# PSUM bank assignment and PE/DVE ordering for scores and chunk states in the attention stage

A Trainium2 kernel in raw Bass, reviewed for correctness before it was run.

## The reference

~~~python
import numpy as np
import jax
import jax.numpy as jnp
def _softmax(x, axis=-1):
    return jax.nn.softmax(x, axis=axis)
def _gelu(x):
    return jax.nn.gelu(x, approximate=True)
def _silu(x):
    return jax.nn.silu(x)
def _sigmoid(x):
    return jax.nn.sigmoid(x)
def _layernorm(x, axis=-1, eps=1e-05):
    m = jnp.mean(x, axis=axis, keepdims=True)
    v = jnp.var(x, axis=axis, keepdims=True)
    return (x - m) / jnp.sqrt(v + eps)
def _scatter_add(tgt, idx, src, axis=0):
    return tgt.at[idx].add(src)
def _segment_sum(src, seg, n):
    return jax.ops.segment_sum(src, seg, n)
kernel_name = 'mk_macaron_d1_jaxref_r8_a5b7fc'
def setup_inputs(seed: int=0):
    np.random.seed(seed)
    _w = jnp.asarray
    def _L0_attn_setup():
        import jax, jax.numpy as jnp
        import numpy as np
        from jax import lax
        B, N, D = (4, 512, 256)
        E = 128
        H = D // E
        CHUNK = 64
        EPS = 1e-06
        def rmsnorm(x, w):
            var = jnp.mean(jnp.square(x), axis=-1, keepdims=True)
            return x * lax.rsqrt(var + EPS) * w
        def chunked_gla(q, v, log_f):
            b, n, h, e = q.shape
            nc = n // CHUNK
            k = 1.0 - jnp.exp(log_f)
            def to_chunks(t):
                return t.reshape(b, nc, CHUNK, h, e).transpose(1, 0, 2, 3, 4)
            qs, ks_, vs, lfs = map(to_chunks, (q, k, v, log_f))
            A = jnp.cumsum(lfs, axis=2)
            mask = jnp.tril(jnp.ones((CHUNK, CHUNK), dtype=bool))
            def step(S, xs):
                qc, kc, vc, Ac = xs
                q_dec = qc * jnp.exp(Ac)
                k_dec = kc * jnp.exp(-Ac)
                scores = jnp.einsum('bthe,bshe->bhts', q_dec, k_dec)
                scores = jnp.where(mask[None, None], scores, 0.0)
                o_intra = jnp.einsum('bhts,bshe->bthe', scores, vc)
                o_inter = jnp.einsum('bthe,bhef->bthf', q_dec, S)
                A_last = Ac[:, -1]
                k_rem = kc * jnp.exp(A_last[:, None] - Ac)
                S_new = jnp.exp(A_last)[..., None] * S + jnp.einsum('bthe,bthf->bhef', k_rem, vc)
                return (S_new, o_intra + o_inter)
            S0 = jnp.zeros((b, h, e, e), dtype=q.dtype)
            _, o = lax.scan(step, S0, (qs, ks_, vs, A))
            return o.transpose(1, 0, 2, 3, 4).reshape(b, n, h, e)
        key = jax.random.key(seed)
        ks = jax.random.split(key, 6)
        std = 0.02
        x = jax.random.normal(ks[0], (B, N, D), dtype=jnp.float32)
        Wq = jax.random.normal(ks[1], (D, D), dtype=jnp.float32) * std
        Wk = jax.random.normal(ks[2], (D, D), dtype=jnp.float32) * std
        Wv = jax.random.normal(ks[3], (D, D), dtype=jnp.float32) * std
        Wo = jax.random.normal(ks[4], (D, D), dtype=jnp.float32) * std
        norm_w = jnp.ones((D,), dtype=jnp.float32)
        return {'x': x, 'Wq': Wq, 'Wk': Wk, 'Wv': Wv, 'Wo': Wo, 'norm_w': norm_w}
    _L0_attn_in = _L0_attn_setup()
    def _L0_ffn_setup():
        import jax, jax.numpy as jnp
        import numpy as np
        TOP_K = 4
        def _silu_and_mul(gu):
            g, u = jnp.split(gu, 2, axis=-1)
            return jax.nn.silu(g) * u
        key = jax.random.key(seed)
        ks = jax.random.split(key, 7)
        H, E, I, Is = (256, 16, 176, 704)
        s = 0.02
        return {'hidden_states': jax.random.normal(ks[0], (4, 128, H), dtype=jnp.float32), 'gate_w': jax.random.normal(ks[1], (E, H), dtype=jnp.float32) * s, 'sgate_w': jax.random.normal(ks[2], (1, H), dtype=jnp.float32) * s, 'w13': jax.random.normal(ks[3], (E, 2 * I, H), dtype=jnp.float32) * s, 'w2': jax.random.normal(ks[4], (E, H, I), dtype=jnp.float32) * s, 'shared_gate_up_w': jax.random.normal(ks[5], (2 * Is, H), dtype=jnp.float32) * s, 'shared_down_w': jax.random.normal(ks[6], (H, Is), dtype=jnp.float32) * s}
    _L0_ffn_in = _L0_ffn_setup()
    _d = {'L0_attn_x': _L0_attn_in['x'], 'L0_attn_Wq': _L0_attn_in['Wq'], 'L0_attn_Wk': _L0_attn_in['Wk'], 'L0_attn_Wv': _L0_attn_in['Wv'], 'L0_attn_Wo': _L0_attn_in['Wo'], 'L0_attn_norm_w': _L0_attn_in['norm_w'], 'L0_ffn_gate_w': _L0_ffn_in['gate_w'], 'L0_ffn_sgate_w': _L0_ffn_in['sgate_w'], 'L0_ffn_w13': _L0_ffn_in['w13'], 'L0_ffn_w2': _L0_ffn_in['w2'], 'L0_ffn_shared_gate_up_w': _L0_ffn_in['shared_gate_up_w'], 'L0_ffn_shared_down_w': _L0_ffn_in['shared_down_w']}
    _x0 = _d['L0_attn_x']
    _d['L0_attn_x'] = jax.random.normal(jax.random.fold_in(jax.random.key(seed), 1), (1, 1024, 256), dtype=_x0.dtype)
    del _x0
    return _d
def reference(L0_attn_x, L0_attn_Wq, L0_attn_Wk, L0_attn_Wv, L0_attn_Wo, L0_attn_norm_w, L0_ffn_gate_w, L0_ffn_sgate_w, L0_ffn_w13, L0_ffn_w2, L0_ffn_shared_gate_up_w, L0_ffn_shared_down_w):
    def _L0_attn_ref(x, Wq, Wk, Wv, Wo, norm_w):
        import jax, jax.numpy as jnp
        import numpy as np
        from jax import lax
        B, N, D = (4, 512, 256)
        E = 128
        H = D // E
        CHUNK = 64
        EPS = 1e-06
        def rmsnorm(x, w):
            var = jnp.mean(jnp.square(x), axis=-1, keepdims=True)
            return x * lax.rsqrt(var + EPS) * w
        def chunked_gla(q, v, log_f):
            b, n, h, e = q.shape
            nc = n // CHUNK
            k = 1.0 - jnp.exp(log_f)
            def to_chunks(t):
                return t.reshape(b, nc, CHUNK, h, e).transpose(1, 0, 2, 3, 4)
            qs, ks_, vs, lfs = map(to_chunks, (q, k, v, log_f))
            A = jnp.cumsum(lfs, axis=2)
            mask = jnp.tril(jnp.ones((CHUNK, CHUNK), dtype=bool))
            def step(S, xs):
                qc, kc, vc, Ac = xs
                q_dec = qc * jnp.exp(Ac)
                k_dec = kc * jnp.exp(-Ac)
                scores = jnp.einsum('bthe,bshe->bhts', q_dec, k_dec)
                scores = jnp.where(mask[None, None], scores, 0.0)
                o_intra = jnp.einsum('bhts,bshe->bthe', scores, vc)
                o_inter = jnp.einsum('bthe,bhef->bthf', q_dec, S)
                A_last = Ac[:, -1]
                k_rem = kc * jnp.exp(A_last[:, None] - Ac)
                S_new = jnp.exp(A_last)[..., None] * S + jnp.einsum('bthe,bthf->bhef', k_rem, vc)
                return (S_new, o_intra + o_inter)
            S0 = jnp.zeros((b, h, e, e), dtype=q.dtype)
            _, o = lax.scan(step, S0, (qs, ks_, vs, A))
            return o.transpose(1, 0, 2, 3, 4).reshape(b, n, h, e)
        b, n, d = x.shape
        q = jax.nn.silu(x @ Wq.T)
        f = jax.nn.sigmoid(x @ Wk.T)
        log_f = jax.nn.log_sigmoid(f)
        v = x @ Wv.T
        q, v, log_f = (t.reshape(b, n, H, E) for t in (q, v, log_f))
        o = chunked_gla(q, v, log_f)
        o = o.reshape(b, n, d)
        o = rmsnorm(o, norm_w)
        return o @ Wo.T
    def _L0_ffn_ref(hidden_states, gate_w, sgate_w, w13, w2, shared_gate_up_w, shared_down_w):
        import jax, jax.numpy as jnp
        import numpy as np
        TOP_K = 4
        def _silu_and_mul(gu):
            g, u = jnp.split(gu, 2, axis=-1)
            return jax.nn.silu(g) * u
        B, S, H = hidden_states.shape
        x = hidden_states.reshape(-1, H)
        E = gate_w.shape[0]
        shared = _silu_and_mul(x @ shared_gate_up_w.T) @ shared_down_w.T
        shared = shared * jax.nn.sigmoid(x @ sgate_w.T)
        router_logits = x @ gate_w.T
        routing_weights = jax.nn.softmax(router_logits.astype(jnp.float32), axis=-1)
        topk_w, topk_ids = jax.lax.top_k(routing_weights, TOP_K)
        def body(acc, ew):
            w13_e, w2_e, e = ew
            coef = jnp.sum(jnp.where(topk_ids == e, topk_w, 0.0), axis=-1)
            h = _silu_and_mul(x @ w13_e.T)
            acc = acc + (h @ w2_e.T).astype(jnp.float32) * coef[:, None]
            return (acc, None)
        init = jnp.zeros((x.shape[0], H), dtype=jnp.float32)
        sparse_out, _ = jax.lax.scan(body, init, (w13, w2, jnp.arange(E)))
        out = shared + sparse_out.astype(x.dtype)
        return out.reshape(B, S, H)
    x = L0_attn_x
    x = x + 0.5 * _L0_ffn_ref(_layernorm(x, axis=-1), L0_ffn_gate_w, L0_ffn_sgate_w, L0_ffn_w13, L0_ffn_w2, L0_ffn_shared_gate_up_w, L0_ffn_shared_down_w)
    x = x + _L0_attn_ref(_layernorm(x, axis=-1), L0_attn_Wq, L0_attn_Wk, L0_attn_Wv, L0_attn_Wo, L0_attn_norm_w)
    x = x + 0.5 * _L0_ffn_ref(_layernorm(x, axis=-1), L0_ffn_gate_w, L0_ffn_sgate_w, L0_ffn_w13, L0_ffn_w2, L0_ffn_shared_gate_up_w, L0_ffn_shared_down_w)
    return x
_drawn_inputs = setup_inputs
def setup_inputs(seed=0):
    import zlib
    import numpy as np
    out = dict(_drawn_inputs(seed))
    spreads = {'L0_attn_norm_w': (1.0, 0.2)}
    factors = {'L0_attn_Wk': 5.016,
     'L0_ffn_gate_w': 8.0,
     'L0_ffn_sgate_w': 8.0,
     'L0_ffn_w13': 8.0,
     'L0_ffn_w2': 8.0,
     'L0_ffn_shared_gate_up_w': 4.254,
     'L0_ffn_shared_down_w': 4.256}
    for name, (base, spread) in spreads.items():
        noise = np.random.default_rng([zlib.crc32(name.encode()), seed]).standard_normal(out[name].shape)
        drawn = base * np.exp(spread * noise) if base else spread * noise
        out[name] = jnp.asarray(drawn.astype(out[name].dtype))
    for name, factor in factors.items():
        out[name] = (out[name] * factor).astype(out[name].dtype)
    return out
~~~

## The kernel before

This version failed with a data race:

~~~text
PsumBankConflict: PSUM bank conflict (core 0): PE WRITE(ps) and the earlier DVE READ(ps) both use PSUM bank 7, partitions 0-31, and nothing orders them: the earlier instruction is DVE instruction #277 and engine PE is only synchronized with DVE instructions through #275. Two engines may not access one 2048-byte PSUM bank within the same 32-partition quadrant at the same time, reads included and whether or not their bytes overlap (here partitions 0-127 on DVE and 0-127 on PE): the bank is one single-ported RAM per partition and the hardware does not arbitrate. On trn2 the NEFF runs to completion and NRT reports TRAINIUM_NC_ERROR_TYPE_PSUM_COLLISION (NRT_EXEC_COMPLETED_WITH_ERR, code 1004), a colliding read can return corrupted data and a colliding Activation or DVE write is mostly dropped; measured for every pairing of a PE write, an Activation read or write and a DVE read or write in one block, clean across quadrants and across banks. Order the two with a semaphore wait, or put them on different banks. (neuron-cc's scheduler fences such pairs, in a pass concourse does not run; Tile serializes the accesses to each PSUM bank.)
[cut]
~~~

~~~python
from contextlib import ExitStack
import numpy as np
import concourse.bass as bass
from concourse import mybir
F32 = mybir.dt.float32
F32R = mybir.dt.float32r
I32 = mybir.dt.int32
ALU = mybir.AluOpType
ACT = mybir.ActivationFunctionType
AX = mybir.AxisListType
P = 128
N = 1024
D = 256
KD = D // P
HALF = 512
NE, TOPK = 16, 4
FE, FS = 176, 704
GRP = 16
NJ = -(-(NE * FE + FS) // P)
NG = NJ * P // GRP
WC = 2 * KD * P + D
NC = NE + 1
NT = N // P
CH = 64
NH = 2
LN_EPS, RMS_EPS = 1e-5, 1e-6
UNITS = 2 * NJ
NM = NJ // 2
C_ONES, C_ID, C_TRI, C_REM, C_CHUNK = 0, 128, 256, 512, 640
C_ALL = 642
def spread(a, axis, n):
    a = a.unsqueeze(axis)
    shape = list(a.shape)
    shape[axis] = n
    return a.broadcast_to(shape)
def macaron(nc, xT, wffn, wgate, wkqv, woT, normw, consts, out):
    ctx = ExitStack()
    def sb(name, shape, dt=F32):
        return ctx.enter_context(nc.sbuf_tensor(name, shape, dt))
    def sem(name):
        return ctx.enter_context(nc.semaphore(name))
    with ctx:
        ps = ctx.enter_context(nc.psum_tensor("ps", [P, 8, HALF], F32))
        coef_dram = nc.dram_tensor("coef_groups", [NG, N], F32, kind="Internal").ap()
        cst = sb("cst", [P, C_ALL])
        X = sb("X", [P, KD, N])
        XN = sb("XN", [P, KD, N])
        XH = sb("XH", [P, KD, N], F32R)
        XL = sb("XL", [P, KD, N], F32R)
        WR = sb("WR", [P, NJ, WC])
        WH = [sb(f"WH{p}", [P, WC], F32R) for p in range(2)]
        WL = [sb(f"WL{p}", [P, WC], F32R) for p in range(2)]
        WG = sb("WG", [P, KD, NC])
        WA = sb("WA", [P, KD, 3 * D])
        WO = sb("WO", [P, NH, D])
        nw = sb("nw", [P, NH])
        eps_ln = sb("eps_ln", [P, 1])
        eps_rms = sb("eps_rms", [P, 1])
        one = sb("one", [P, 1])
        ar = sb("ar", [P, 15 * HALF])
        def area(at, n):
            return ar[:, at:at + n]
        Dv = [sb(f"Dv{h}", [P, KD, HALF]) for h in range(2)]
        Sq = [area(h * 2 * HALF, 2 * HALF).rearrange("p (k n) -> p k n", k=KD) for h in range(2)]
        Lv = [area((4 + h) * HALF, HALF) for h in range(2)]
        Rs = [area((6 + h) * HALF, HALF) for h in range(2)]
        CB = [area(2 * p * HALF, N) for p in range(2)]
        Sg = [area((4 + h) * HALF, HALF) for h in range(2)]
        Tc = [area((6 + h) * HALF, HALF) for h in range(2)]
        Hf = [area((8 + h) * HALF, HALF) for h in range(2)]
        HH = [sb(f"HH{h}", [P, HALF], F32R) for h in range(2)]
        HL = [sb(f"HL{h}", [P, HALF], F32R) for h in range(2)]
        lg = sb("lg", [P, NT, NE])
        pe_ = sb("pe_", [P, NT, NE])
        pr = sb("pr", [P, NT, NE])
        m8 = sb("m8", [P, NT, 8])
        t1 = sb("t1", [P, NT])
        t2 = sb("t2", [P, NT])
        sgt = sb("sgt", [P, NT])
        gt = sb("gt", [P, NT, NE])
        eq = sb("eq", [P, NT, NE])
        cs = [sb(f"cs{i}", [P, NT, 2 * NE]) for i in range(2)]
        cf = sb("cf", [P, NT, NC])
        cT = sb("cT", [NC, N])
        XT = [sb(f"XT{p}", [P, KD, P]) for p in range(2)]
        Ea = area(0, 512)
        Aa = area(512, 512)
        Ra = [area(1024 + 512 * p, 512) for p in range(2)]
        Qa = [area(2048 + 256 * p, 256) for p in range(2)]
        Ga = area(2560, 256)
        La = [area(2816 + 256 * p, 256) for p in range(2)]
        Xa = [area(3328 + 256 * p, 256) for p in range(2)]
        E13 = [area(3840 + 512 * p, 512) for p in range(2)]
        E2 = [area(4864 + 256 * p, 256) for p in range(2)]
        Ka = [area(5376 + 256 * p, 256) for p in range(2)]
        QD = [area(5888 + 256 * p, 256) for p in range(2)]
        KD_ = [area(6400 + 256 * p, 256) for p in range(2)]
        KR = [area(6912 + 256 * p, 256) for p in range(2)]
        QKT = [Dv[0][:, p, :].rearrange("p (i n) -> p i n", i=4) for p in range(2)]
        Va = [Dv[1][:, 0, p * D:(p + 1) * D] for p in range(2)]
        DC = [sb(f"DC{p}", [P, NH, 2]) for p in range(2)]
        SM = [sb(f"SM{p}", [P, NH * P]) for p in range(2)]
        ST = [sb(f"ST{i}", [P, NH, P]) for i in range(4)]
        OT = XN
        ones = cst[:, C_ONES:C_ONES + P]
        ident = cst[:, C_ID:C_ID + P]
        tri = cst[:, C_TRI:C_TRI + P]
        tri2 = cst[:, C_TRI:C_TRI + NH * P].bitcast(I32)
        rem = cst[:, C_REM:C_REM + P]
        chunk = cst[:, C_CHUNK:C_CHUNK + 2]
        s_xin = [sem(f"s_xin{h}") for h in range(2)]
        s_cst, s_wg, s_wa, s_out, s_cg = (sem(n) for n in ("s_cst", "s_wg", "s_wa", "s_out", "s_cg"))
        s_wr = [sem(f"s_wr{p}") for p in range(2)]
        s_cb = [sem(f"s_cb{p}") for p in range(2)]
        s_set = sem("s_set")
        s_mean, s_d, s_sq, s_var, s_ln, s_rs, s_xn, s_xh, s_xl, s_xr = (
            sem(n) for n in "s_mean s_d s_sq s_var s_ln s_rs s_xn s_xh s_xl s_xr".split())
        s_lg, s_lgc, s_ex, s_sgx, s_coef, s_ct, s_cts, s_chain = (
            sem(n) for n in "s_lg s_lgc s_ex s_sgx s_coef s_ct s_cts s_chain".split())
        s_wh, s_wl, s_g, s_u, s_si, s_tc, s_h, s_hh, s_hl, s_l2 = (
            sem(n) for n in "s_wh s_wl s_g s_u s_si s_tc s_h s_hh s_hl s_l2".split())
        (a_xt, a_kq, a_z, a_e, a_v, a_a, a_r, a_q, a_g, a_L, a_ex, a_b, a_e3, a_k, a_qk, a_kr, a_c, a_qkT,
         a_s, a_kv, a_sm, a_s1, a_st, a_o, a_ow, a_wo) = (
            sem("a_" + n) for n in ("xt kq z e v a r q g L ex b e3 k qk kr c qkT s kv sm s1 st o ow wo").split())
        f_sq, f_ss, f_ln, f_r, f_y, f_t = (sem("f_" + n) for n in "sq ss ln r y t".split())
        block = ctx.enter_context(nc.Block())
        def wait(eng, s, v):
            if isinstance(v, int) and v <= 0:
                return
            eng.wait_ge(s, v)
        def half(h):
            return slice(h * HALF, (h + 1) * HALF)
        def kv_bank(h, c):
            return ps[:, 2, h * P:(h + 1) * P] if c == 0 else ps[:, 7, (NH + h) * P:(NH + h + 1) * P]
        def turns(eng, body, last):
            body(0)
            with eng.Fori(1, last) as m:
                body(m)
            body(last)
        @block.sync
        def _(sp):
            def load_w(j, p):
                sp.dma_start(WR[:, bass.ds(j, 1), :], wffn[bass.ds(j, 1), :, :].rearrange("a p n -> p a n")).then_inc(s_wr[p], 16)
            def load_cb(j, p):
                src = coef_dram[bass.ds(j * (P // GRP), P // GRP), :]
                sp.dma_start(CB[p], spread(src, 1, GRP)).then_inc(s_cb[p], 16)
            for h in range(2):
                sp.dma_start(X[:, :, half(h)], xT[:, :, half(h)]).then_inc(s_xin[h], 16)
                if h == 0:
                    sp.dma_start(cst[:, :], consts).then_inc(s_cst, 16)
            sp.dma_start(WG[:, :, :], wgate).then_inc(s_wg, 16)
            load_w(0, 0)
            load_w(1, 1)
            sp.dma_start(WA[:, :, :], wkqv).then_inc(s_wa, 16)
            sp.dma_start(WO[:, :, :], woT).then_inc(s_wa, 16)
            sp.dma_start(nw[:, :], normw).then_inc(s_wa, 16)
            for p in range(2):
                sp.wait_ge(s_wr[p], 16)
                load_w(2 + p, p)
            for f in range(2):
                sp.wait_ge(s_cts, f + 1)
                er = NE * (FE // GRP)
                rows = coef_dram[0:er, :].rearrange("(e r) n -> e r n", r=FE // GRP)
                sp.dma_start(rows, spread(cT[0:NE, :], 1, FE // GRP)).then_inc(s_cg, 16)
                sp.dma_start(coef_dram[er:NG, :].rearrange("(a r) n -> a r n", a=1),
                             spread(cT[NE:NC, :], 1, NG - er)).then_inc(s_cg, 16)
                sp.wait_ge(s_cg, 32 * (f + 1))
                for p in range(2):
                    load_cb(p, p)
                def turn(m, weights):
                    for p in range(2):
                        if weights:
                            sp.wait_ge(s_wr[p], 16 * (m + 2))
                            load_w(2 * m + 4 + p, p)
                        sp.wait_ge(s_tc, UNITS * f + 4 * m + 2 + 2 * p)
                        load_cb(2 * m + 2 + p, p)
                if f == 0:
                    with sp.Fori(0, NM - 2) as m:
                        turn(m, True)
                    turn(NM - 2, False)
                else:
                    with sp.Fori(0, NM - 1) as m:
                        turn(m, False)
            for h in range(2):
                sp.wait_ge(s_xr, 5 + h)
                sp.dma_start(out[:, :, half(h)], X[:, :, half(h)]).then_inc(s_out, 16)
            sp.wait_ge(s_out, 32)
        @block.tensor
        def _(pe):
            def norm_stats(c):
                for h in range(2):
                    if c == 0:
                        if h == 0:
                            pe.wait_ge(s_cst, 16)
                        pe.wait_ge(s_xin[h], 16)
                    else:
                        pe.wait_ge(s_xr, 2 * (c - 1) + h + 1)
                    for k in range(KD):
                        mm = pe.matmul(ps[:, 4 + h, :], ones, X[:, k, half(h)], start=k == 0, stop=k == KD - 1)
                    mm.then_inc(s_mean, 1)
                for h in range(2):
                    pe.wait_ge(s_sq, 2 * c + h + 1)
                    for k in range(KD):
                        mm = pe.matmul(ps[:, 6 + h, :], ones, Sq[h][:, k, :], start=k == 0, stop=k == KD - 1)
                    mm.then_inc(s_var, 1)
            def logits(f):
                if f == 0:
                    pe.wait_ge(s_wg, 16)
                pe.wait_ge(s_xn, 4 * f + 2)
                for t in range(NT):
                    for k in range(KD):
                        mm = pe.matmul(ps[:, 0, t * NC:(t + 1) * NC], XN[:, k, t * P:(t + 1) * P], WG[:, k, :],
                                       start=k == 0, stop=k == KD - 1)
                mm.then_inc(s_lg, 1)
            def turn_coefs(f):
                pe.wait_ge(s_coef, f + 1)
                for t in range(NT):
                    mm = pe.transpose(ps[0:NC, 1 + t // 4, (t % 4) * P:(t % 4 + 1) * P], cf[:, t, :], ident)
                mm.then_inc(s_ct, 1)
            def first(f, u, j, p, h):
                if isinstance(u, int) and u < 2:
                    pe.wait_ge(s_xl, 2 * f + h + 1)
                if h == 0:
                    wait(pe, s_wl, NJ * f + j + 1)
                for what, bank, done, freed in ((0, 4, s_g, s_si), (1, 6, s_u, s_h)):
                    wait(pe, freed, UNITS * f + u - 1)
                    n = 0
                    for w, x in ((WH, XH), (WH, XL), (WL, XH)):
                        for k in range(KD):
                            col = (what * KD + k) * P
                            mm = pe.matmul(ps[:, bank + h, :], w[p][:, col:col + P], x[:, k, half(h)],
                                           start=n == 0, stop=n == 5)
                            n += 1
                    mm.then_inc(done, 1)
            def second(f, u, p, h, start, stop):
                wait(pe, s_hl, UNITS * f + u + 1)
                n = 0
                for w, x in ((WH, HH), (WH, HL), (WL, HH)):
                    for k in range(KD):
                        col = 2 * KD * P + k * P
                        mm = pe.matmul(ps[:, 2 * h + k, :], w[p][:, col:col + P], x[h][:, :],
                                       start=start and n < 2, stop=stop and n >= 4, skip_group_check=True)
                        n += 1
                mm.then_inc(s_l2, 1)
            def ffn(f):
                first(f, 0, 0, 0, 0)
                def turn(m):
                    for k in range(4):
                        k1 = k + 1
                        if not (isinstance(m, int) and m == NM - 1 and k == 3):
                            first(f, 4 * m + k1, 2 * m + k1 // 2, k1 // 2 % 2, k1 % 2)
                        if isinstance(m, int) and m == 0 and k == 0:
                            turn_coefs(f)
                        second(f, 4 * m + k, k // 2, k % 2, isinstance(m, int) and m == 0 and k < 2,
                               isinstance(m, int) and m == NM - 1 and k >= 2)
                turns(pe, turn, NM - 1)
            def attention():
                pe.wait_ge(s_wa, 48)
                def project(t, p):
                    wait(pe, a_xt, t + 1)
                    wait(pe, a_q, t)
                    for k in range(KD):
                        mm = pe.matmul(ps[:, 4, :], XT[p][:, k, :], WA[:, k, 0:2 * D], start=k == 0, stop=k == KD - 1)
                    mm.then_inc(a_kq, 1)
                    wait(pe, a_v, t)
                    for k in range(KD):
                        mm = pe.matmul(ps[:, 5, 0:D], XT[p][:, k, :], WA[:, k, 2 * D:3 * D], start=k == 0, stop=k == KD - 1)
                    mm.then_inc(a_z, 1)
                def sums(t, p):
                    wait(pe, a_L, t + 1)
                    wait(pe, a_e3, t)
                    pe.matmul(ps[:, 6, 0:D], tri, La[p], start=True, stop=True)
                    pe.matmul(ps[:, 6, D:2 * D], rem, La[p], start=True, stop=True)
                    for h in range(NH):
                        mm = pe.matmul(ps[:, 0, 2 * h:2 * h + 2], La[p][:, h * P:(h + 1) * P], chunk, start=True, stop=True)
                    mm.then_inc(a_b, 1)
                def turn_qk(t, p):
                    wait(pe, a_qk, t + 1)
                    wait(pe, a_qkT, t)
                    for i, src in enumerate((QD, KD_)):
                        for h in range(NH):
                            mm = pe.transpose(ps[:, 3, (2 * i + h) * P:(2 * i + h + 1) * P], src[p][:, h * P:(h + 1) * P], ident)
                    mm.then_inc(a_c, 1)
                def scores(t, p):
                    wait(pe, a_qkT, t + 1)
                    wait(pe, a_sm, t)
                    for h in range(NH):
                        mm = pe.matmul(ps[:, 7, h * P:(h + 1) * P], QKT[p][:, 2 + h, :], QKT[p][:, h, :], start=True, stop=True)
                    mm.then_inc(a_s, 1)
                def kv(t, p):
                    wait(pe, a_kr, t + 1)
                    wait(pe, a_v, t + 1)
                    wait(pe, a_st, t)
                    for h in range(NH):
                        for c in range(2):
                            r = slice(c * CH, (c + 1) * CH)
                            mm = pe.matmul(kv_bank(h, c), KR[p][r, h * P:(h + 1) * P],
                                           Va[p][r, h * P:(h + 1) * P], start=True, stop=True)
                    mm.then_inc(a_kv, 1)
                def outputs(t, p):
                    wait(pe, a_sm, t + 1)
                    wait(pe, a_s1, t + 1)
                    wait(pe, a_ow, t)
                    for h in range(NH):
                        pe.matmul(ps[:, 1, h * P:(h + 1) * P], Va[p][:, h * P:(h + 1) * P], SM[p][:, h * P:(h + 1) * P],
                                  start=True, stop=False, skip_group_check=True)
                        for c in range(2):
                            mm = pe.matmul(ps[:, 1, h * P + c * CH:h * P + (c + 1) * CH], ST[2 * p + c][:, h, :],
                                           QKT[p][:, h, c * CH:(c + 1) * CH], start=False, stop=c == 1, skip_group_check=True)
                    mm.then_inc(a_o, 1)
                def step(t, p):
                    project(t, p)
                    first_tile = isinstance(t, int) and t == 0
                    if not first_tile:
                        turn_qk(t - 1, 1 - p)
                        scores(t - 1, 1 - p)
                        kv(t - 1, 1 - p)
                    sums(t, p)
                    if not first_tile:
                        outputs(t - 1, 1 - p)
                def turn(m):
                    for p in range(2):
                        step(2 * m + p, p)
                turn(0)
                with pe.Fori(1, NT // 2) as m:
                    turn(m)
                turn_qk(NT - 1, 1)
                scores(NT - 1, 1)
                kv(NT - 1, 1)
                outputs(NT - 1, 1)
                for h in range(2):
                    pe.wait_ge(f_sq, h + 1)
                    for k in range(NH):
                        mm = pe.matmul(ps[:, 4 + h, :], ones, Sq[h][:, k, :], start=k == 0, stop=k == NH - 1)
                    mm.then_inc(f_ss, 1)
                pe.wait_ge(a_wo, 1)
                for h in range(2):
                    if h == 1:
                        pe.wait_ge(a_st, NT)
                    for d in range(KD):
                        for k in range(NH):
                            mm = pe.matmul(ps[:, (6 if h == 0 else 2) + d, :], WO[:, k, d * P:(d + 1) * P], OT[:, k, half(h)],
                                           start=k == 0, stop=k == NH - 1)
                    mm.then_inc(f_y, 1)
            norm_stats(0)
            logits(0)
            ffn(0)
            norm_stats(1)
            attention()
            norm_stats(2)
            logits(1)
            ffn(1)
        @block.scalar
        def _(act):
            def norm_scale(c):
                for h in range(2):
                    act.wait_ge(s_d, 2 * c + h + 1)
                    act.activation(Sq[h], Dv[h][:, :, :], ACT.Square).then_inc(s_sq, 1)
                for h in range(2):
                    act.wait_ge(s_var, 2 * c + h + 1)
                    act.activation(Lv[h], ps[:, 6 + h, :], ACT.Ln, bias=eps_ln[:, :]).then_inc(s_ln, 1)
                    act.wait_ge(s_ln, 2 * c + h + 1)
                    act.activation(Rs[h], Lv[h], ACT.Exp, scale=-0.5).then_inc(s_rs, 1)
            def split_x(f):
                for h in range(2):
                    act.wait_ge(s_xn, 4 * f + h + 1)
                    act.activation(XH[:, :, half(h)], XN[:, :, half(h)], ACT.Copy).then_inc(s_xh, 1)
            def split_w(f, j, p):
                if f == 0:
                    act.wait_ge(s_wr[p], 16 * (j // 2 + 1) if isinstance(j, int) else 8 * (j - p) + 16)
                wait(act, s_l2, UNITS * f + 2 * j - 2)
                act.activation(WH[p][:, :], WR[:, bass.ds(j, 1), :].rearrange("p a n -> p (a n)"), ACT.Copy).then_inc(s_wh, 1)
            def router(f):
                act.wait_ge(s_lgc, f + 1)
                act.activation(pe_[:, :, :], lg[:, :, :], ACT.Exp).then_inc(s_ex, 1)
                sgate = ps[:, 0, 0:NT * NC].rearrange("p (t c) -> p t c", c=NC)[:, :, NE]
                act.activation(sgt[:, :], sgate, ACT.Exp, scale=-1.0).then_inc(s_sgx, 1)
            def ffn(f):
                def silu(u, h):
                    wait(act, s_g, UNITS * f + u + 1)
                    wait(act, s_tc, UNITS * f + u - 1)
                    act.activation(Sg[h], ps[:, 4 + h, :], ACT.Silu).then_inc(s_si, 1)
                def high(u, h):
                    wait(act, s_h, UNITS * f + u + 1)
                    wait(act, s_l2, UNITS * f + u - 1)
                    act.activation(HH[h][:, :], Hf[h], ACT.Copy).then_inc(s_hh, 1)
                def turn(m):
                    for k in range(4):
                        silu(4 * m + k, k % 2)
                        if isinstance(m, int) and m == 0 and k == 0:
                            act.wait_ge(s_ct, f + 1)
                            act.activation(cT[:, :], ps[0:NC, 1:3, :], ACT.Copy).then_inc(s_cts, 1)
                        high(4 * m + k, k % 2)
                        if k == 0 and not (isinstance(m, int) and m == 0):
                            split_w(f, 2 * m + 1, 1)
                        if k == 2 and not (isinstance(m, int) and m == NM - 1):
                            split_w(f, 2 * m + 2, 0)
                turns(act, turn, NM - 1)
            def attention():
                def gates(t, p):
                    wait(act, a_kq, t + 1)
                    wait(act, a_a, t)
                    act.activation(Ea, ps[:, 4, :], ACT.Exp, scale=-1.0).then_inc(a_e, 1)
                    wait(act, a_z, t + 1)
                    wait(act, a_o, t - 1)
                    act.activation(Va[p], ps[:, 5, 0:D], ACT.Copy).then_inc(a_v, 1)
                def logs(t, p):
                    wait(act, a_r, t + 1)
                    act.activation(Ga, Ra[p][:, 0:D], ACT.Exp, scale=-1.0).then_inc(a_g, 1)
                    wait(act, a_g, t + 1)
                    wait(act, a_b, t - 1)
                    act.activation(La[p], Ga, ACT.Ln, bias=one[:, :]).then_inc(a_L, 1)
                    wait(act, a_L, t + 1)
                    wait(act, a_k, t - 1)
                    act.activation(Xa[p], La[p], ACT.Exp, scale=-1.0).then_inc(a_ex, 1)
                def decays(t, p):
                    wait(act, a_b, t + 1)
                    wait(act, a_qk, t - 1)
                    wait(act, a_kr, t - 1)
                    wait(act, a_st, t - 1)
                    act.activation(E2[p], ps[:, 6, 0:D], ACT.Exp)
                    act.activation(E13[p], ps[:, 6, :], ACT.Exp, scale=-1.0)
                    act.activation(DC[p][:, :, :], ps[:, 0, 0:4].rearrange("p (h c) -> p h c", h=NH), ACT.Exp,
                                   scale=-1.0).then_inc(a_e3, 1)
                def turned(t, p):
                    wait(act, a_c, t + 1)
                    wait(act, a_o, t - 1)
                    act.activation(QKT[p], ps[:, 3, :].rearrange("p (i n) -> p i n", i=4), ACT.Copy).then_inc(a_qkT, 1)
                def outputs(t):
                    wait(act, a_o, t + 1)
                    o = ps[:, 1, 0:NH * P].rearrange("p (h n) -> p h n", h=NH)
                    act.activation(OT[:, :, bass.ts(t, P)], o, ACT.Copy).then_inc(a_ow, 1)
                def step(t, p):
                    gates(t, p)
                    first_tile = isinstance(t, int) and t == 0
                    if not first_tile:
                        turned(t - 1, 1 - p)
                    logs(t, p)
                    decays(t, p)
                    if not first_tile:
                        outputs(t - 1)
                def turn(m):
                    for p in range(2):
                        step(2 * m + p, p)
                turn(0)
                with act.Fori(1, NT // 2) as m:
                    turn(m)
                turned(NT - 1, 1)
                outputs(NT - 1)
                for h in range(2):
                    act.wait_ge(a_ow, NT // 2 * (h + 1))
                    act.activation(Sq[h], OT[:, :, half(h)], ACT.Square).then_inc(f_sq, 1)
                for h in range(2):
                    act.wait_ge(f_ss, h + 1)
                    act.activation(Lv[h], ps[:, 4 + h, :], ACT.Ln, bias=eps_rms[:, :]).then_inc(f_ln, 1)
                    act.wait_ge(f_ln, h + 1)
                    act.activation(Rs[h], Lv[h], ACT.Exp, scale=-0.5).then_inc(f_r, 1)
            act.wait_ge(s_set, 1)
            norm_scale(0)
            split_x(0)
            split_w(0, 0, 0)
            split_w(0, 1, 1)
            router(0)
            ffn(0)
            norm_scale(1)
            attention()
            norm_scale(2)
            split_x(1)
            split_w(1, 0, 0)
            split_w(1, 1, 1)
            router(1)
            ffn(1)
        @block.gpsimd
        def _(pool):
            def ffn(f):
                def weigh(u, m, p, h):
                    wait(pool, s_si, UNITS * f + u + 1)
                    if h == 0:
                        wait(pool, s_cb[p], 16 * (NM * f + m + 1))
                    wait(pool, s_h, UNITS * f + u - 1)
                    pool.tensor_tensor(Tc[h], Sg[h], CB[p][:, half(h)], ALU.mult).then_inc(s_tc, 1)
                def turn(m):
                    for k in range(4):
                        weigh(4 * m + k, m, k // 2, k % 2)
                turns(pool, turn, NM - 1)
            def attention():
                def stage(t, p):
                    if isinstance(t, int) and t < 2:
                        pool.wait_ge(s_xn, 4)
                    wait(pool, a_z, t - 1)
                    pool.tensor_copy(XT[p][:, :, :], XN[:, :, bass.ts(t, P)]).then_inc(a_xt, 1)
                def k_rem(t, p):
                    wait(pool, a_k, t + 1)
                    wait(pool, a_e3, t + 1)
                    wait(pool, a_kv, t - 1)
                    pool.tensor_tensor(KR[p], Ka[p], E13[p][:, D:2 * D], ALU.mult).then_inc(a_kr, 1)
                def turn(m):
                    for p in range(2):
                        if not (isinstance(m, int) and m == NT // 2 - 1 and p == 1):
                            stage(2 * m + p + 1, 1 - p)
                        k_rem(2 * m + p, p)
                stage(0, 0)
                turns(pool, turn, NT // 2 - 1)
            ffn(0)
            attention()
            ffn(1)
        @block.vector
        def _(dve):
            chain = [0]
            def link(ins):
                chain[0] += 1
                ins.then_inc(s_chain, 1)
                dve.wait_ge(s_chain, chain[0])
            def over_k(a):
                return spread(a, 1, KD)
            def norm(c):
                for h in range(2):
                    dve.wait_ge(s_mean, 2 * c + h + 1)
                    dve.tensor_tensor(Dv[h][:, :, :], X[:, :, half(h)], over_k(ps[:, 4 + h, :]), ALU.subtract).then_inc(s_d, 1)
                for h in range(2):
                    dve.wait_ge(s_rs, 2 * c + h + 1)
                    dve.wait_ge(s_d, 2 * c + h + 1)
                    dve.tensor_tensor(XN[:, :, half(h)], Dv[h][:, :, :], over_k(Rs[h]), ALU.mult).then_inc(s_xn, 1)
            def split_x(f):
                for h in range(2):
                    dve.wait_ge(s_xh, 2 * f + h + 1)
                    dve.tensor_tensor(XL[:, :, half(h)], XN[:, :, half(h)], XH[:, :, half(h)].bitcast(F32),
                                      ALU.subtract).then_inc(s_xl, 1)
            def split_w(f, j, p):
                wait(dve, s_wh, NJ * f + j + 1)
                dve.tensor_tensor(WL[p][:, :], WR[:, bass.ds(j, 1), :].rearrange("p a n -> p (a n)"),
                                  WH[p][:, :].bitcast(F32), ALU.subtract).then_inc(s_wl, 1)
            def experts(a):
                return spread(a, 2, NE)
            def router(f):
                dve.wait_ge(s_lg, f + 1)
                logit = ps[:, 0, 0:NT * NC].rearrange("p (t c) -> p t c", c=NC)[:, :, 0:NE]
                link(dve.tensor_reduce(t1[:, :], logit, AX.X, ALU.max))
                dve.tensor_tensor(lg[:, :, :], logit, experts(t1[:, :]), ALU.subtract).then_inc(s_lgc, 1)
                dve.wait_ge(s_ex, f + 1)
                link(dve.tensor_reduce(t1[:, :], pe_[:, :, :], AX.X, ALU.add))
                link(dve.reciprocal(t2[:, :], t1[:, :]))
                link(dve.tensor_tensor(pr[:, :, :], pe_[:, :, :], experts(t2[:, :]), ALU.mult))
                for t in range(NT - 1):
                    dve.max(m8[:, t, :], pr[:, t, :])
                link(dve.max(m8[:, NT - 1, :], pr[:, NT - 1, :]))
                kth = experts(m8[:, :, TOPK - 1])
                dve.tensor_tensor(gt[:, :, :], pr[:, :, :], kth, ALU.is_gt)
                link(dve.tensor_tensor(eq[:, :, :], pr[:, :, :], kth, ALU.is_equal))
                dve.tensor_reduce(t1[:, :], gt[:, :, :], AX.X, ALU.add)
                link(dve.tensor_copy(cs[0][:, :, NE:2 * NE], eq[:, :, :]))
                a = 0
                for shift in (1, 2, 4, 8):
                    link(dve.tensor_tensor(cs[1 - a][:, :, NE:2 * NE], cs[a][:, :, NE:2 * NE],
                                           cs[a][:, :, NE - shift:2 * NE - shift], ALU.add))
                    a = 1 - a
                link(dve.tensor_tensor(lg[:, :, :], cs[a][:, :, NE:2 * NE], experts(t1[:, :]), ALU.add))
                link(dve.scalar_tensor_tensor(pe_[:, :, :], lg[:, :, :], float(TOPK), eq[:, :, :], ALU.is_le, ALU.mult))
                link(dve.tensor_tensor(gt[:, :, :], gt[:, :, :], pe_[:, :, :], ALU.add))
                dve.tensor_tensor(cf[:, :, 0:NE], pr[:, :, :], gt[:, :, :], ALU.mult)
                dve.wait_ge(s_sgx, f + 1)
                link(dve.tensor_scalar(t2[:, :], sgt[:, :], 1.0, None, ALU.add))
                dve.reciprocal(cf[:, :, NE], t2[:, :]).then_inc(s_coef, 1)
            def ffn(f):
                def hidden(u, h):
                    wait(dve, s_tc, UNITS * f + u + 1)
                    wait(dve, s_u, UNITS * f + u + 1)
                    wait(dve, s_hl, UNITS * f + u - 1)
                    dve.tensor_tensor(Hf[h], ps[:, 6 + h, :], Tc[h], ALU.mult).then_inc(s_h, 1)
                def low(u, h):
                    wait(dve, s_hh, UNITS * f + u + 1)
                    dve.tensor_tensor(HL[h][:, :], Hf[h], HH[h][:, :].bitcast(F32), ALU.subtract).then_inc(s_hl, 1)
                def turn(m):
                    for k in range(4):
                        hidden(4 * m + k, k % 2)
                        low(4 * m + k, k % 2)
                        if k == 0 and not (isinstance(m, int) and m == 0):
                            split_w(f, 2 * m + 1, 1)
                        if k == 2 and not (isinstance(m, int) and m == NM - 1):
                            split_w(f, 2 * m + 2, 0)
                turns(dve, turn, NM - 1)
                dve.wait_ge(s_l2, UNITS * (f + 1))
                for h in range(2):
                    dve.scalar_tensor_tensor(X[:, :, half(h)], ps[:, 2 * h:2 * h + 2, :], 0.5, X[:, :, half(h)],
                                             ALU.mult, ALU.add).then_inc(s_xr, 1)
            def attention():
                for k in range(NH):
                    if k == 0:
                        dve.wait_ge(s_wa, 48)
                    ins = dve.tensor_scalar(WO[:, k, :], WO[:, k, :], nw[:, k:k + 1], None, ALU.mult)
                ins.then_inc(a_wo, 1)
                def sigmoids(t, p):
                    wait(dve, a_e, t + 1)
                    dve.tensor_scalar(Aa, Ea, 1.0, None, ALU.add).then_inc(a_a, 1)
                    wait(dve, a_a, t + 1)
                    wait(dve, a_g, t - 1)
                    dve.reciprocal(Ra[p], Aa).then_inc(a_r, 1)
                    wait(dve, a_r, t + 1)
                    dve.tensor_tensor(Qa[p], ps[:, 4, D:2 * D], Ra[p][:, D:2 * D], ALU.mult).then_inc(a_q, 1)
                def decayed(t, p):
                    wait(dve, a_ex, t + 1)
                    wait(dve, a_kr, t - 1)
                    dve.tensor_scalar(Ka[p], Xa[p], -1.0, 1.0, ALU.mult, ALU.add).then_inc(a_k, 1)
                    wait(dve, a_k, t + 1)
                    wait(dve, a_e3, t + 1)
                    wait(dve, a_c, t - 1)
                    dve.tensor_tensor(QD[p], Qa[p], E13[p][:, 0:D], ALU.mult)
                    dve.tensor_tensor(KD_[p], Ka[p], E2[p], ALU.mult).then_inc(a_qk, 1)
                def states(t, p):
                    wait(dve, a_st, t)
                    wait(dve, a_s, t + 1)
                    wait(dve, a_o, t - 1)
                    wait(dve, a_kv, t + 1)
                    for c in range(2):
                        if c == 1:
                            dve.copy_predicated(SM[p][:, :], tri2, ps[:, 7, 0:NH * P]).then_inc(a_sm, 1)
                            wait(dve, a_s1, t + 1)
                            wait(dve, a_o, t)
                        to = ST[(2 * p + c + 1) % 4]
                        for h in range(NH):
                            ins = dve.scalar_tensor_tensor(to[:, h, :], ST[2 * p + c][:, h, :], DC[p][:, h, c:c + 1],
                                                           kv_bank(h, c), ALU.mult, ALU.add)
                        ins.then_inc((a_s1, a_st)[c], 1)
                def step(t, p):
                    sigmoids(t, p)
                    first_tile = isinstance(t, int) and t == 0
                    if not first_tile:
                        states(t - 1, 1 - p)
                    decayed(t, p)
                def turn(m):
                    for p in range(2):
                        step(2 * m + p, p)
                turn(0)
                with dve.Fori(1, NT // 2) as m:
                    turn(m)
                states(NT - 1, 1)
                for h in range(2):
                    dve.wait_ge(f_y, h + 1)
                    dve.wait_ge(f_r, h + 1)
                    b = 6 if h == 0 else 2
                    dve.tensor_tensor(Dv[h][:, :, :], ps[:, b:b + 2, :], over_k(Rs[h]), ALU.mult).then_inc(f_t, 1)
                    dve.wait_ge(f_t, h + 1)
                    dve.tensor_tensor(X[:, :, half(h)], X[:, :, half(h)], Dv[h][:, :, :], ALU.add).then_inc(s_xr, 1)
            dve.memset(eps_ln[:, :], LN_EPS)
            dve.memset(eps_rms[:, :], RMS_EPS)
            dve.memset(one[:, :], 1.0).then_inc(s_set, 1)
            for a in range(2):
                dve.memset(cs[a][:, :, 0:NE], 0.0)
                dve.memset(SM[a][:, :], 0.0)
            link(dve.memset(ST[0][:, :, :], 0.0))
            norm(0)
            split_x(0)
            split_w(0, 0, 0)
            split_w(0, 1, 1)
            router(0)
            ffn(0)
            norm(1)
            attention()
            norm(2)
            split_x(1)
            split_w(1, 0, 0)
            split_w(1, 1, 1)
            router(1)
            ffn(1)
def layout(inputs):
    a = {k: np.asarray(v) for k, v in inputs.items()}
    def tiles(w):
        return np.ascontiguousarray(w.reshape(-1, P, w.shape[1]).transpose(1, 0, 2))
    w13, w2 = a["L0_ffn_w13"], a["L0_ffn_w2"]
    sgu, sd = a["L0_ffn_shared_gate_up_w"], a["L0_ffn_shared_down_w"]
    pad = np.zeros((NJ * P - NE * FE - FS, D), w13.dtype)
    gate = np.concatenate([w13[:, :FE].reshape(-1, D), sgu[:FS], pad])
    up = np.concatenate([w13[:, FE:].reshape(-1, D), sgu[FS:], pad])
    down = np.concatenate([w2.transpose(0, 2, 1).reshape(-1, D), sd.T, pad])
    w = np.empty((NJ, P, WC), w13.dtype)
    for i, m in enumerate((gate, up)):
        part = m.reshape(NJ, P, KD, P).transpose(0, 3, 2, 1)
        w[:, :, i * KD * P:(i + 1) * KD * P] = part.reshape(NJ, P, KD * P)
    w[:, :, 2 * KD * P:] = down.reshape(NJ, P, D)
    s, t = np.arange(P)[:, None], np.arange(P)[None, :]
    same = s // CH == t // CH
    tri = (same & (s <= t)).astype(np.float32)
    c = np.zeros((P, C_ALL), np.float32)
    c[:, C_ONES:C_ONES + P] = 1.0 / D
    c[:, C_ID:C_ID + P] = np.eye(P)
    c[:, C_TRI:C_TRI + P] = tri
    c[:, C_TRI + P:C_TRI + 2 * P] = tri
    c[:, C_REM:C_REM + P] = same & (s > t)
    c[:, C_CHUNK:C_CHUNK + 2] = s // CH == np.arange(2)[None, :]
    return {
        "xT": tiles(a["L0_attn_x"][0].T),
        "wffn": w,
        "wgate": tiles(np.concatenate([a["L0_ffn_gate_w"], a["L0_ffn_sgate_w"]]).T),
        "wkqv": tiles(np.concatenate([a["L0_attn_Wk"], a["L0_attn_Wq"], a["L0_attn_Wv"]]).T),
        "woT": tiles(a["L0_attn_Wo"].T),
        "normw": np.ascontiguousarray(a["L0_attn_norm_w"].reshape(NH, P).T),
        "consts": c,
    }
def kernel(**inputs):
    import concourse.bacc as bacc
    from concourse.bass_utils import run_bass_kernel_spmd
    nc = bacc.Bacc("TRN2", target_bir_lowering=False, num_devices=1)
    arrays = layout(inputs)
    args = [nc.dram_tensor(k, v.shape, mybir.dt.from_np(v.dtype), kind="ExternalInput").ap() for k, v in arrays.items()]
    out = nc.dram_tensor("out_t", (P, KD, N), F32, kind="ExternalOutput").ap()
    macaron(nc, *args, out)
    r = run_bass_kernel_spmd(nc, [arrays], core_ids=[0])
    y = r.results[0]["out_t"]
    return np.ascontiguousarray(y.transpose(2, 1, 0).reshape(1, N, D))
~~~

## The change

The change regroups the attention stage's PSUM use. Score tiles now share bank 2 with the first chunk's key-value product, and the second chunk's product has bank 7 to itself. PE waits on `a_st` before it writes either bank again, both in the tile loop and before the output projection. The score semaphore `a_s` is dropped, because `a_kv` is raised later on the same in-order engine and already covers the scores.

~~~diff
--- before.py
+++ after.py
@@ -119,10 +119,10 @@
             sem(n) for n in "s_lg s_lgc s_ex s_sgx s_coef s_ct s_cts s_chain".split())
         s_wh, s_wl, s_g, s_u, s_si, s_tc, s_h, s_hh, s_hl, s_l2 = (
             sem(n) for n in "s_wh s_wl s_g s_u s_si s_tc s_h s_hh s_hl s_l2".split())
         (a_xt, a_kq, a_z, a_e, a_v, a_a, a_r, a_q, a_g, a_L, a_ex, a_b, a_e3, a_k, a_qk, a_kr, a_c, a_qkT,
-         a_s, a_kv, a_sm, a_s1, a_st, a_o, a_ow, a_wo) = (
-            sem("a_" + n) for n in ("xt kq z e v a r q g L ex b e3 k qk kr c qkT s kv sm s1 st o ow wo").split())
+         a_kv, a_sm, a_s1, a_st, a_o, a_ow, a_wo) = (
+            sem("a_" + n) for n in ("xt kq z e v a r q g L ex b e3 k qk kr c qkT kv sm s1 st o ow wo").split())
         f_sq, f_ss, f_ln, f_r, f_y, f_t = (sem("f_" + n) for n in "sq ss ln r y t".split())
         block = ctx.enter_context(nc.Block())
         def wait(eng, s, v):
             if isinstance(v, int) and v <= 0:
@@ -130,9 +130,9 @@
             eng.wait_ge(s, v)
         def half(h):
             return slice(h * HALF, (h + 1) * HALF)
         def kv_bank(h, c):
-            return ps[:, 2, h * P:(h + 1) * P] if c == 0 else ps[:, 7, (NH + h) * P:(NH + h + 1) * P]
+            return ps[:, 2, (NH + h) * P:(NH + h + 1) * P] if c == 0 else ps[:, 7, h * P:(h + 1) * P]
         def turns(eng, body, last):
             body(0)
             with eng.Fori(1, last) as m:
                 body(m)
@@ -282,16 +282,14 @@
                             mm = pe.transpose(ps[:, 3, (2 * i + h) * P:(2 * i + h + 1) * P], src[p][:, h * P:(h + 1) * P], ident)
                     mm.then_inc(a_c, 1)
                 def scores(t, p):
                     wait(pe, a_qkT, t + 1)
-                    wait(pe, a_sm, t)
+                    wait(pe, a_st, t)
                     for h in range(NH):
-                        mm = pe.matmul(ps[:, 7, h * P:(h + 1) * P], QKT[p][:, 2 + h, :], QKT[p][:, h, :], start=True, stop=True)
-                    mm.then_inc(a_s, 1)
+                        pe.matmul(ps[:, 2, h * P:(h + 1) * P], QKT[p][:, 2 + h, :], QKT[p][:, h, :], start=True, stop=True)
                 def kv(t, p):
                     wait(pe, a_kr, t + 1)
                     wait(pe, a_v, t + 1)
-                    wait(pe, a_st, t)
                     for h in range(NH):
                         for c in range(2):
                             r = slice(c * CH, (c + 1) * CH)
                             mm = pe.matmul(kv_bank(h, c), KR[p][r, h * P:(h + 1) * P],
@@ -333,11 +331,10 @@
                     for k in range(NH):
                         mm = pe.matmul(ps[:, 4 + h, :], ones, Sq[h][:, k, :], start=k == 0, stop=k == NH - 1)
                     mm.then_inc(f_ss, 1)
                 pe.wait_ge(a_wo, 1)
-                for h in range(2):
-                    if h == 1:
-                        pe.wait_ge(a_st, NT)
+                pe.wait_ge(a_st, NT)
+                for h in range(2):
                     for d in range(KD):
                         for k in range(NH):
                             mm = pe.matmul(ps[:, (6 if h == 0 else 2) + d, :], WO[:, k, d * P:(d + 1) * P], OT[:, k, half(h)],
                                            start=k == 0, stop=k == NH - 1)
@@ -607,14 +604,13 @@
                     dve.tensor_tensor(QD[p], Qa[p], E13[p][:, 0:D], ALU.mult)
                     dve.tensor_tensor(KD_[p], Ka[p], E2[p], ALU.mult).then_inc(a_qk, 1)
                 def states(t, p):
                     wait(dve, a_st, t)
-                    wait(dve, a_s, t + 1)
                     wait(dve, a_o, t - 1)
                     wait(dve, a_kv, t + 1)
                     for c in range(2):
                         if c == 1:
-                            dve.copy_predicated(SM[p][:, :], tri2, ps[:, 7, 0:NH * P]).then_inc(a_sm, 1)
+                            dve.copy_predicated(SM[p][:, :], tri2, ps[:, 2, 0:NH * P]).then_inc(a_sm, 1)
                             wait(dve, a_s1, t + 1)
                             wait(dve, a_o, t)
                         to = ST[(2 * p + c + 1) % 4]
                         for h in range(NH):
~~~

## The check

The check is the build for the chip, then a run in the instruction-level simulator with its race detector on. The run must end, and the outputs must be finite and agree with the reference within bounds. The ways it can end:

A. it passes
B. a data race: two accesses to the same memory (SBUF, PSUM or DRAM) that nothing orders, a PSUM bank conflict among them
C. a semaphore race: a wait that different increments can meet, or an increment or clear that is not ordered with a wait and can change what the wait sees
D. deadlock or hang: instructions wait on each other for ever, whether the build finds the cycle, the simulator stops, or the run times out
E. NaN or inf turns up in an output or on the way
F. wrong values: finite, but they differ from the reference by more than the check allows
G. a read of memory that was never written or still holds another tile's data, or an access out of bounds
H. the build refuses the kernel: no space, an operand or instruction that the hardware rules do not allow, or a check of the builder such as low-precision accumulation
I. the chip stops the program with an error

## The review, before the run

**Where the old conflict was.** DVE instructions before the end of attention, counting executed ones: 8 memsets, 4 norm, 2 `split_x`, 2 `split_w`, 27 router, 140 FFN, 4 norm, 2 `WO`. That is 189. Eight tiles at 11 each bring it to 277.

So #277 is the last `scalar_tensor_tensor` of `states(NT - 1)`, reading bank 7, and #275 is its `copy_predicated`. PE had followed DVE only through `a_sm`, in `outputs(NT - 1)`. It then wrote bank 7 in the h=0 output projection, where only h=1 waited for `a_st`. Now `pe.wait_ge(a_st, NT)` precedes both halves and covers #276 and #277.

**Banks 2 and 7 in the loop.**
- `scores(t)` waits `a_st >= t`, so all five DVE instructions of `states(t-1)` are finished. That includes the `copy_predicated` read of bank 2, which precedes the `a_st` increment in DVE order.
- `kv(t)` follows `scores(t)` on PE, so dropping its own `a_st` wait loses nothing.
- `turn_qk(t)` already waits `a_qk >= t+1`, which DVE raises in `decayed(t)`, after `states(t-1)`.
- DVE reads only after `wait(dve, a_kv, t + 1)`. The increment sits on the last kv matmul, and PE completes in order, so the scores are covered without `a_s`.
- While DVE reads banks 2 and 7, PE can reach only banks 0, 1, 4, 5 and 6. ACT touches neither bank in the loop.

**First use (t=0, no wait).** Bank 2 was last read by the FFN's final DVE update, and `norm_stats(1)` waited for `s_xr` 1 and 2. Bank 7 was last read by ACT's `Ln`. It is ordered through `s_rs`, `s_xn >= 4` on Pool, then `a_xt`.

**Shared bank, written bits.** Every score and kv matmul is its own `start=True, stop=True` group on disjoint columns: scores 0–255, kv 256–511. A later start clears bits, not data, as the Trainium skill's PSUM page states. The old bank 7 already mixed scores and kv this way.

**Row tiles.** kv with c=0 uses rows 0–63 and c=1 uses rows 64–127. They still land in different banks. Scores use all 128 rows before c=0, the same kind of sequence the old bank 7 had.

**Deadlock.** `scores(t)` needs `states(t-1)`. That needs `kv(t-1)` and `outputs(t-2)`, both earlier on PE. The final `a_st >= 8` needs `a_kv` 8 and `a_o` 7, also issued earlier. No cycle.

**State and mask buffers.** `ST` and `SM` keep their waits: `a_o >= t-1`, then `a_o >= t` before c=1. `a_s1` and `a_sm` still precede `outputs(t)`.

**After attention, where the old run had not been shown clean.**
- f_y h=1 writes banks 2 and 3: `a_st` covers 2, and `a_qkT` 8 covers 3.
- `norm_stats(2)` waits `s_xr` 3 and 4, after DVE's reads of 6/7 and 2/3 and, through `f_r`, after ACT's reads of 4 and 5.
- `logits(1)` needs `s_xn` 6, which `norm(2)` supplies.
- In `ffn(1)`, `WH` reuse waits `s_l2` 54 and 56, matching the 56 increments of `ffn(0)`.
- `s_cb[p]` gets 14 loads per FFN per parity, so Pool's last wait of 16·28 is met.
- CB overlaps `Sq`, but its load follows `s_cts` 2, after PE's variance matmuls.
- The output DMAs wait `s_xr` 5 and 6, the last two increments.

**Numerics.** `copy_predicated` reads the columns where scores are written, and `tri2` still masks s ≤ t within a chunk. `kv_bank` serves both writer and reader, so the relocation is consistent. The decay sum reaches at most about 44, so exponentials stay finite in fp32. Expert grouping, gate order, the RMS weight folded into `WO`, and the output layout match the reference.

**Least trusted.** The handover from attention to the projection and second FFN, because it is the stretch reached after the earlier failure. Its waits close on paper.

A 87%, B 4%, C 1%, D 1%, E 1%, F 4%, G 1%, H 1%, I 0%.

Forecast: A

## The result

The version passed the check.

## Why

**The tail that failed before.** The earlier message names a DVE read of bank 7, instruction #277, with PE synchronized through #275. Counted in order from one, 189 DVE instructions precede the tiles, and eight tiles of 11 give 277. On that count #277 is the last `scalar_tensor_tensor` of `states(NT - 1)`, and #275 is its `copy_predicated`.

This fits the old code. PE's last news of DVE was `wait(pe, a_sm, t + 1)` in the last `outputs`. The projection then wrote banks 6 and 7 for h=0, because only h=1 waited for `a_st`.

The new version puts `pe.wait_ge(a_st, NT)` before both halves. The count of 8 is reached only when the last tile's c=1 updates finish. Put back under `if h == 1`, the wait would leave the same gap, since bank 7 still holds the c=1 product.

**Reuse of banks 2 and 7 in the loop.** `scores(t)` waits `a_st >= t`. That increment follows both c=0 updates, the `copy_predicated` and both c=1 updates of the tile before. `kv(t)` comes later on PE and inherits the wait.

A second edge covers the same reads: `turn_qk(t)` waits `a_qk >= t + 1`, and `decayed(t)` follows `states(t-1)` on DVE. In the old code this edge alone kept `scores(t)` off the c=1 reads of bank 7, because `a_sm` fires before them. The reported conflict was at the tail, which agrees with that edge holding in the loop.

**Removal of `a_s`.** `states` now learns of the scores through `wait(dve, a_kv, t + 1)`. In `step` and in the tail, `scores` precedes `kv`, and the increment sits on the last kv matmul. The Trainium skill's tensor engine page says that matmuls complete in program order. With `kv` placed before `scores`, `a_kv` would no longer cover the scores, and the `copy_predicated` could read them too early.

**Two products in one bank.** Scores take columns 0–255 of bank 2, and the c=0 product takes 256–511. Each matmul is a complete `start=True, stop=True` group, so a later start clears written-bits that nothing still needs. If one of these groups had accumulated over several matmuls across another's start, its partial sum would have been overwritten.

**Agreement of the moved addresses.** PE and DVE both go through `kv_bank`, so that move cannot split them. The scores are addressed by hand twice: `ps[:, 2, h * P:(h + 1) * P]` on PE and `ps[:, 2, 0:NH * P]` in `copy_predicated`. A reader left at bank 7 would have taken the c=1 product as scores, which is finite and wrong.

**No cycle.** The last `a_st` needs `a_kv` 8 and `a_o` 7. PE issues both before it waits.

**What the evidence does not settle.** The pass covers the whole change. A version with only the hoisted wait, or only the new banks, was not run. By the code, the hoisted wait closes the reported pair, and the bank move and the loss of `a_s` leave PE's writes and DVE's reads of banks 2 and 7 ordered. The earlier message names one conflict, so further faults in the old code cannot be excluded. The numerical margin of the pass is not shown.

## On a chip

The pass does not show how the chip treats a full-height score matmul followed at once in bank 2 by a kv matmul on rows 0–63. The Trainium skill's PSUM page reports collisions between two row tiles of one tiling mode in one bank, which is a different case, so this point rests on nothing measured there. No chip run is shown.

## The review in hindsight

The forecast was right. The step that decided it was counting DVE instructions to 277, which tied the old report to the last update of `states(NT - 1)`. From there the review found that `pe.wait_ge(a_st, NT)` now "precedes both halves and covers #276 and #277". It then closed the loop with both `a_st` and the older `a_qk` edge, and replaced `a_s` by PE order plus `a_kv`. It also followed the waits on into the second FFN, the stretch after the earlier report.

One sentence is loose: "Scores use all 128 rows before c=0, the same kind of sequence the old bank 7 had." In the old code the h=0, c=0 product went to bank 2. It therefore lay between the scores and the first kv product in bank 7, which used rows 64–127. In the new code a product on rows 0–63 follows the scores directly in the same bank. The order of the loops in `kv` and the two forms of `kv_bank` show the difference. It did not affect this check.

## What to carry to other kernels

When a bank conflict is reported at the end of a pipelined loop, count out the instruction named and look at the first writes after the loop. Inside the loop other waits may order the banks by chance, and the tail may lack them. When a semaphore is removed because a later one on the same engine covers it, check that the engine completes such work in issue order, which a DMA queue does not, and that the covered work is issued first in the loop and in the tail alike. When data moves between banks, compare every hand-written address on the writing and reading sides.
